# A change to a kernel

A Trainium2 kernel in raw Bass. Each change is traced through the code before it is run; then its result is given, and at the end why.

## The inputs

From the reference program:

~~~python
kernel_name = 'mk_sandwich_d1_jaxref_r4_17c95f'
~~~

The reference program's inputs, by name, type and shape:

~~~text
L0_attn_hidden_states: float32 [2, 2048, 256]
L0_attn_Wq: float32 [256, 256]
L0_attn_bq: float32 [256]
L0_attn_Wk: float32 [256, 256]
L0_attn_bk: float32 [256]
L0_attn_Wv: float32 [256, 256]
L0_attn_bv: float32 [256]
L0_attn_Wo: float32 [768, 256]
L0_attn_bo: float32 [256]
L0_attn_Wg: float32 [256, 3]
L0_attn_bg: float32 [3]
L0_attn_Wc: float32 [1024, 256]
L0_attn_bc: float32 [256]
L0_attn_Ws: float32 [256, 1]
L0_attn_bs: float32 [1]
L0_ffn_wqkv: float32 [2, 256, 1536]
L0_ffn_q_scale: float32 [2, 64]
L0_ffn_k_scale: float32 [2, 64]
L0_ffn_wo: float32 [2, 512, 256]
L0_ffn_ln_g: float32 [2, 256]
L0_ffn_ln_b: float32 [2, 256]
L0_ffn_w1: float32 [2, 256, 1364]
L0_ffn_b1: float32 [2, 1364]
L0_ffn_w2: float32 [2, 682, 256]
L0_ffn_b2: float32 [2, 256]
~~~

## The kernel

This version passes the check below. Parts that the changes do not touch are left out, as marked.

~~~python
from contextlib import ExitStack
import numpy as np
import concourse.bass as bass
from concourse import mybir
ALU = mybir.AluOpType
ACT = mybir.ActivationFunctionType
F32 = mybir.dt.float32
F32R = mybir.dt.float32r
AX_X = mybir.AxisListType.X
P = 128
B, N, D = 2, 2048, 256
DC = D // P
NB = B * N // P
BPB = N // P
GB = 4
NG = NB // GB
GPB = NG // B
GT = GB * P
RATIO, SEL, WIN = 4, 128, 64
NCOMP = N // RATIO
SCALE = 0.25
WK = WIN + WIN // 2
ROUNDS = SEL // 8
DEPTH, HEADS, DH = 2, 8, 64
INNER = HEADS * DH
QK_SCALE = 8.0
HID = 682
FC = 6
FW = 114
BIG = 1e30
MARK = -3.4e38
def fw(j):
    return min(FW, HID - j * FW)
def hs_slot(t):
    return t + t // BPB
def build(nc, x0, Wq, bq, Wk, bk, Wv, bv, Wo, bo, Wg, bg, Wc, bc, Ws, bs,
          wqkv, q_scale, k_scale, wo, ln_g, ln_b, w1, b1, w2, b2, rope_base, out):
    with ExitStack() as ctx:
        base = [(nc.sbuf_base + 63) // 64 * 64]
        def place(name, shape, dt=F32):
            size = 4 * int(np.prod(shape[1:]))
            at = base[0]
            base[0] += (size + 31) // 32 * 32
            assert base[0] <= nc.sbuf_top, (name, base[0])
            return nc.alloc_sbuf_tensor_at(name, shape, dt, offset=at)
        def sem(name):
            return ctx.enter_context(nc.semaphore(name))
        x_sb = place("x_sb", [P, NB, D])
        hs_attn = place("hs_attn", [P, NB + B, P])
        hs_ffn = place("hs_ffn", [P, NB + B, P])
# ... lines 51 to 81 left out
        qT = place("qT", [P, HEADS // 2, 2, P])
        kT = place("kT", [P, HEADS // 2, 2, P])
        v_sb = place("v_sb", [P, 2, INNER])
        prob = place("prob", [P, 6, 2, P])
        neg_max = place("neg_max", [P, HEADS])
        psums = place("psums", [P, HEADS])
        pinv = place("pinv", [P, HEADS])
        pT = place("pT", [P, 2, 4 * P])
        oT = place("oT", [P, INNER // P, P])
        base[0] = rope_at
        hn = place("hn", [P, GB, D])
        h_full = place("h_full", [P, DC, GT])
        gelu_sb = place("gelu_sb", [P, 2, GT])
        act_full = place("act_full", [P, 2, GT])
        base[0] = work_base
        h_hi = place("h_hi", [P, 2, DC, GT], F32R)
        h_lo = place("h_lo", [P, 2, DC, GT], F32R)
        act_hi = place("act_hi", [P, 3, GT], F32R)
        act_lo = place("act_lo", [P, 3, GT], F32R)
        bst = place("bst", [P, GB, 2, 6])
        mv = place("mv", [P, GB, 2])
        rstd = place("rstd", [P, GB])
        base[0] = work_base
        f_x1 = place("f_x1", [P, 2, GB, D])
        f_y = place("f_y", [P, 2, GB, D])
        f_bst = place("f_bst", [P, GB, 6])
        f_mv = place("f_mv", [P, 2, GB, 2])
        f_rstd = place("f_rstd", [P, 2, GB])
        base[0] = stage0_base
        xnT = place("xnT", [P, DC, B * N])
        wq_sb = place("wq_sb", [P, DC, D])
        wk_sb = place("wk_sb", [P, DC, D])
        wv_sb = place("wv_sb", [P, DC, D])
        wc_sb = place("wc_sb", [P, RATIO * DC, D])
        wo3_sb = place("wo3_sb", [P, 3 * DC, D])
        wsg_sb = place("wsg_sb", [P, DC, 36])
        bsg_sb = place("bsg_sb", [P, 1])
        bqkc_sb = place("bqkc_sb", [P, 3, DC])
        bv_bc = place("bv_bc", [P, D])
        bo_bc = place("bo_bc", [P, D])
        rows = place("rows", [64, N])
        left = place("left", [64, N])
        place_row = place("place_row", [64, N])
        top8 = place("top8", [64, 8])
        iota1 = place("iota1", [P, P])
        turned = raw[:, 2, 0:BPB * 64].rearrange("p (c n) -> p c n", n=64)
        gate = place("gate", [P, BPB, B, 3])
        gsum = place("gsum", [P, BPB, B])
        mask_win = place("mask_win", [P, WK])
        after_const = base[0]
        x_in = place("x_in", [P, 2, GB, D])
        xn_st = place("xn_st", [P, GB, D])
        l_bst = place("l_bst", [P, GB, 6])
        l_mv = place("l_mv", [P, GB, 2])
        l_rstd = place("l_rstd", [P, GB])
        x0_in = x_in[:].rearrange("p a b d -> p (a b) d")
        m_bst = place("m_bst", [P, 6])
        m_mv = place("m_mv", [P, 2, 2])
        m_t = place("m_t", [P, 6])
        m_scale = place("m_scale", [P, 2])
        f_bst1 = place("f_bst1", [P, 6])
        f_mv1 = place("f_mv1", [P, 2])
        f_r = place("f_r", [P, 1])
        xw = place("xw", [P, DC, WK])
        qTw = place("qTw", [P, DC, 2, WIN])
        kTw = place("kTw", [P, DC, WK])
        vw = place("vw", [P, D])
        pw = place("pw", [P, WK])
        w_max = place("w_max", [P, 4])
        pTw = place("pTw", [P, P])
        cTw = place("cTw", [P, DC, P])
        base[0] = after_const
        tokT = place("tokT", [P, DC, NCOMP])
        qTc = place("qTc", [P, DC, NCOMP])
        kTc = place("kTc", [P, DC, NCOMP])
        vc = place("vc", [P, NCOMP // P, D])
        pc = place("pc", [P, NCOMP])
        pTc = place("pTc", [P, NCOMP // P, NCOMP])
        c_max = place("c_max", [P, 4])
        sel_m = place("sel_m", [P, 2, P])
        cT = place("cT", [P, DC, B * NCOMP + B * P])
        bank = ctx.enter_context(nc.psum_tensor("bank", [P, 8, 512], F32))
        x1_dram = nc.dram_tensor("x1_scratch", [NB, P, D], F32, kind="Internal").ap()
        consts_ready = sem("consts_ready")
        phase_done = sem("phase_done")
        waited = sem("waited")
        def settle(eng):
            eng.sem_inc(waited, 1)
        def end_phase(eng, n):
            eng.drain().then_inc(phase_done, 1)
            eng.wait_ge(phase_done, 5 * n)
            settle(eng)
        w_loaded = sem("w_loaded")
        w_small = sem("w_small")
        x_loaded = [sem("x_loaded0"), sem("x_loaded1")]
        l_stats = sem("l_stats")
        l_stat_step = sem("l_stat_step")
        l_eps = sem("l_eps")
        l_rs = sem("l_rs")
        l_norm = sem("l_norm")
        l_copied = sem("l_copied")
        x0_loaded = sem("x0_loaded")
        m_stats = sem("m_stats")
        m_aggr = sem("m_aggr")
        m_step = sem("m_step")
        m_scaled = sem("m_scaled")
        m_norm = sem("m_norm")
        x1_made = sem("x1_made")
        x1_stats = sem("x1_stats")
        x1_aggr = sem("x1_aggr")
        x1_step = sem("x1_step")
        x1_root = sem("x1_root")
        x_made = sem("x_made")
        xnT_ps = sem("xnT_ps")
        xnT_ready = sem("xnT_ready")
        rows_zero = sem("rows_zero")
        rows_ps = sem("rows_ps")
# ... lines 199 to 321 left out
        def group_of(dram, g):
            return dram[bass.ds(g * GB, GB), :, :].rearrange("t p d -> p t d")
        def col(v):
            return v.rearrange("(c p) -> p c", p=P)
        def row_bc(v):
            return v.rearrange("(o n) -> o n", o=1).broadcast_to([P, v.shape[0]])
        NLOAD = 10
        JOBS = [(NCOMP, 0, 0, 0), (NCOMP, 1, NCOMP, 4), (P, 0, B * NCOMP, 8), (P, 1, B * NCOMP + P, 9)]
# ... lines 330 to 332 left out
        def _(sp):
# ... lines 334 to 359 left out
            with sp.Fori(0, NG // 2) as u:
                for i in range(2):
                    g = u * 2 + i
                    sp.wait_ge(x_made, (g + 1) * GB)
                    sp.dma_start(group_of(x1_dram, g), x_in[:, i]).then_inc(x1_stored, 16)
                    sp.dma_start(hs_attn[1:P, bass.ds(g * GB + g // GPB, GB), :],
                                 x_sb[0:P - 1, bass.ds(g * GB, GB), P:D]).then_inc(hs_moved, 16)
                    sp.dma_start(hs_attn[0:1, bass.ds(g * GB + g // GPB + 1, GB), :],
                                 x_sb[P - 1:P, bass.ds(g * GB, GB), P:D]).then_inc(hs_moved, 16)
                    sp.wait_ge(x1_stored, 16 * (g + 1))
                    sp.wait_ge(x0_loaded, 16 * (g + 2))
# ... lines 371 to 374 left out
            with sp.Fori(0, DEPTH) as lay:
# ... lines 376 to 391 left out
                with sp.Fori(0, NB) as t:
                    sp.wait_ge(x_attn, lay * NB + t + 1)
                    sp.dma_start(hs_ffn[1:P, t + t // BPB, :], x_sb[0:P - 1, t, P:D]).then_inc(hs_ffn_moved, 16)
                    sp.dma_start(hs_ffn[0:1, t + t // BPB + 1, :], x_sb[P - 1:P, t, P:D]).then_inc(hs_ffn_moved, 16)
                sp.wait_ge(hs_ffn_moved, 32 * NB * (lay + 1))
                settle(sp)
# ... lines 398 to 402 left out
                with sp.Fori(0, NG) as g:
                    sp.wait_ge(x_ffn, (lay * NG + g + 1) * 2)
                    sp.dma_start(hs_attn[1:P, bass.ds(g * GB + g // GPB, GB), :],
                                 x_sb[0:P - 1, bass.ds(g * GB, GB), P:D]).then_inc(hs_attn_moved, 16)
                    sp.dma_start(hs_attn[0:1, bass.ds(g * GB + g // GPB + 1, GB), :],
                                 x_sb[P - 1:P, bass.ds(g * GB, GB), P:D]).then_inc(hs_attn_moved, 16)
                sp.wait_ge(hs_attn_moved, 32 * NG * (lay + 1))
                settle(sp)
# ... lines 411 to 417 left out
                    g = u * 2 + i
                    sp.wait_ge(f_sum, g + 1)
                    sp.dma_start(group_of(out_b, g), f_y[:, i]).then_inc(out_stored[i], 16)
                    sp.dma_start(f_x1[:, i], group_of(x1_dram, (g + 2) % NG)).then_inc(f_x1_loaded[i], 16)
            for i in range(2):
                sp.wait_ge(out_stored[i], 16 * (NG // 2))
                sp.wait_ge(f_x1_loaded[i], 16 * (NG // 2 + 1))
        @block.gpsimd
        def _(pool):
            step = [0]
            pool.memset(ident[:], 0.0).then_inc(sc_made, 1)
            pool.memset(mask_tab[:, 0], BIG).then_inc(sc_made, 1)
            pool.memset(mask_tab[:, 1], 0.0).then_inc(sc_made, 1)
            pool.memset(mask_even[:], 0.0).then_inc(sc_made, 1)
            pool.memset(mask_win[:], 0.0).then_inc(sc_made, 1)
            pool.memset(neg_half[:], -0.5).then_inc(sc_made, 1)
            pool.memset(hs_attn[:], 0.0).then_inc(sc_made, 1)
            pool.memset(hs_ffn[:], 0.0).then_inc(sc_made, 1)
            pool.memset(rows[:], 0.0).then_inc(rows_zero, 1)
            pool.memset(wsg_sb[:], 0.0).then_inc(rows_zero, 1)
            pool.memset(warm[:], 1.0).then_inc(sc_made, 1)
            pool.iota(iota1[:], pattern=[[1, P]], base=1, channel_multiplier=0,
                      allow_small_or_imprecise_dtypes=True).then_inc(sc_made, 1)
            pool.wait_ge(sc_made, 10)
            pool.affine_select(out=ident[:], in_=ident[:], compare_op=ALU.not_equal, fill=1.0, base=0,
                               pattern=[[-1, P]], channel_multiplier=1).then_inc(sc_made, 1)
            pool.affine_select(out=mask_tab[:, 1], in_=mask_tab[:, 1], compare_op=ALU.is_ge, fill=BIG, base=0,
                               pattern=[[1, P]], channel_multiplier=-1).then_inc(sc_made, 1)
            pool.affine_select(out=mask_even[:, 0], in_=mask_even[:, 0], compare_op=ALU.is_ge, fill=BIG, base=0,
                               pattern=[[-1, P]], channel_multiplier=1).then_inc(sc_made, 1)
            pool.wait_ge(sc_made, 13)
            pool.affine_select(out=mask_win[0:WIN], in_=mask_win[0:WIN], compare_op=ALU.is_gt, fill=-BIG, base=WIN,
                               pattern=[[-1, WK]], channel_multiplier=0).then_inc(sc_made, 1)
            pool.wait_ge(sc_made, 14)
            pool.affine_select(out=mask_win[WIN:P], in_=mask_win[WIN:P], compare_op=ALU.is_ge, fill=-BIG, base=-WIN // 2,
                               pattern=[[1, WK]], channel_multiplier=0).then_inc(sc_made, 1)
            pool.wait_ge(sc_made, 15)
            pool.tensor_copy(mask_odd[:, 0], mask_tab[:, 1]).then_inc(sc_made, 1)
            pool.tensor_copy(mask_odd[:, 1], mask_even[:, 0]).then_inc(sc_made, 1)
            pool.wait_ge(sc_made, 17)
            pool.tensor_copy(mask_even[:, 1], mask_tab[:, 1]).then_inc(consts_ready, 1)
            def inverse_root(var, out_ap, eps, ready, n_ready, stepped, n_step, done, width):
                pool.wait_ge(ready, n_ready)
                settle(pool)
                pool.tensor_scalar(out_ap, var, eps, None, ALU.add).then_inc(stepped, 1)
                pool.wait_ge(stepped, n_step)
                settle(pool)
                pool.tensor_tensor(out_ap, out_ap, neg_half[:, 0:width], ALU.pow).then_inc(done, 1)
            with pool.Fori(0, NG) as g:
                inverse_root(l_mv[:, :, 1], l_rstd[:], 1e-5, l_stats, (g + 1) * GB, l_eps, g + 1, l_rs, GB)
            end_phase(pool, 1)
            end_phase(pool, 2)
            def add_bias(j):
                pool.tensor_tensor(x_sb[:, j, :], x_sb[:, j, :], bo_bc[:], ALU.add).then_inc(bo_added, 1)
            def double_norm_scale(b):
                pool.wait_ge(m_aggr, b + 1)
                settle(pool)
                var = m_mv[:, b % 2, 1:2]
                pool.tensor_scalar(m_t[:, 0:1], var, 0.25, 1e-6, ALU.mult, ALU.add).then_inc(m_step, 1)
                pool.tensor_scalar(m_t[:, 1:2], var, 0.25, None, ALU.mult).then_inc(m_step, 1)
                pool.wait_ge(m_step, 7 * b + 2)
                pool.tensor_tensor(m_t[:, 0:1], m_t[:, 0:1], neg_half[:, 0:1], ALU.pow).then_inc(m_step, 1)
                pool.wait_ge(m_step, 7 * b + 3)
                pool.tensor_tensor(m_t[:, 2:3], m_t[:, 1:2], m_t[:, 0:1], ALU.mult).then_inc(m_step, 1)
                pool.wait_ge(m_step, 7 * b + 4)
                pool.tensor_tensor(m_t[:, 3:4], m_t[:, 2:3], m_t[:, 0:1], ALU.mult).then_inc(m_step, 1)
                pool.wait_ge(m_step, 7 * b + 5)
                settle(pool)
                pool.tensor_scalar(m_t[:, 4:5], m_t[:, 3:4], 1e-5, 4.0, ALU.add, ALU.mult).then_inc(m_step, 1)
                pool.wait_ge(m_step, 7 * b + 6)
                pool.tensor_tensor(m_t[:, 5:6], m_t[:, 4:5], neg_half[:, 0:1], ALU.pow).then_inc(m_step, 1)
                pool.wait_ge(m_step, 7 * b + 7)
                pool.tensor_tensor(m_scale[:, bass.ds(b % 2, 1)], m_t[:, 5:6], m_t[:, 0:1], ALU.mult).then_inc(m_scaled, 1)
            def x1_norm_root(b):
                inverse_root(f_mv1[:, 1:2], f_r[:], 1e-5, x1_aggr, b + 1, x1_step, b + 1, x1_root, 1)
            add_bias(0)
            add_bias(1)
            double_norm_scale(0)
            with pool.Fori(0, NB - 2) as b:
                x1_norm_root(b)
                double_norm_scale(b + 1)
                add_bias(b + 2)
            x1_norm_root(NB - 2)
            double_norm_scale(NB - 1)
            x1_norm_root(NB - 1)
            end_phase(pool, 3)
            with pool.Fori(0, DEPTH) as lay:
                pool.wait_ge(small_loaded, 64 * (lay + 1))
                settle(pool)
                pool.tensor_scalar(sc_x[:, 0, 0], qk_sc[:, 0], -QK_SCALE, None, ALU.mult).then_inc(sc_made, 1)
                pool.tensor_copy(sc_x[:, 0, 1], qk_sc[:, 1]).then_inc(sc_made, 1)
                for i, s in ((0, QK_SCALE), (1, -1.0)):
                    pool.tensor_scalar(sc_x[:, 1, i, 0:32], qk_sc[:, i, 32:64], s, None, ALU.mult).then_inc(sc_made, 1)
                    pool.tensor_scalar(sc_x[:, 1, i, 32:64], qk_sc[:, i, 0:32], -s, None, ALU.mult).then_inc(sc_made, 1)
                pool.wait_ge(sc_made, 17 + 6 * (lay + 1))
                cs = raw[:, 2, 0:BPB * 64].rearrange("p (t k d) -> p t k d", t=BPB, k=2)
                sn = rope[:, :, 0, 0, :].rearrange("p t (k d) -> p t k d", k=2)
                for i in range(2):
                    for h in range(2):
                        pool.tensor_tensor(rope[:, :, 1, i, 32 * h:32 * h + 32], sn[:, :, i, :],
                                           sc_x[:, 1, i, 32 * h:32 * h + 32][:, None, :].broadcast_to([P, BPB, 32]),
                                           ALU.mult).then_inc(rope_made, 1)
                pool.wait_ge(rope_made, 8 * lay + 4)
                for i in range(2):
                    for h in range(2):
                        pool.tensor_tensor(rope[:, :, 0, i, 32 * h:32 * h + 32], cs[:, :, i, :],
                                           sc_x[:, 0, i, 32 * h:32 * h + 32][:, None, :].broadcast_to([P, BPB, 32]),
                                           ALU.mult).then_inc(rope_made, 1)
                end_phase(pool, 4 + 4 * lay)
                def stage_h(t):
                    pool.tensor_copy(h_in[:, 0], x_sb[:, t, 0:P]).then_inc(h_staged, 1)
                    pool.tensor_copy(h_in[:, 1], hs_attn[:, t + t // BPB, :]).then_inc(h_staged, 1)
                def front(f):
                    pool.wait_ge(ss_floor, f + 1)
                    settle(pool)
                    pool.tensor_tensor(rnorm[:], sumsq[:], neg_half[:], ALU.pow).then_inc(r_ready, 1)
                    pool.wait_ge(rotated, 3 * f + 3)
                    pool.tensor_tensor(qk_cos[:, 0], qk_cos[:, 0], qk_sin[:, 0], ALU.add).then_inc(zq_ready, 1)
                f0 = lay * (NB + 1)
                stage_h(0)
                pool.tensor_copy(mask_even[:, 1], mask_tab[:, 0]).then_inc(mask_set, 1)
                front(f0)
                for t in (1, 2):
                    pool.wait_ge(hT_ps, f0 + lay + t)
                    settle(pool)
                    stage_h(t)
                with pool.Fori(0, NB // 2) as u:
                    for i in range(2):
                        t = u * 2 + i
                        if i == 0:
# ... lines 548 to 557 left out
                def norm_lo(n, half):
                    for c in range(DC):
                        pool.wait_ge(nT_full, 2 * n + c + 1)
                        pool.wait_ge(nT_hi, 2 * n + c + 1)
                        settle(pool)
                        pool.tensor_tensor(h_lo[:, half, c], h_full[:, c], h_hi[:, half, c], ALU.subtract).then_inc(nT_lo, 1)
                n0 = lay * (NG + 1)
                inverse_root(mv[:, :, 1], rstd[:], 1e-5, n_aggr, (n0 + 1) * GB, n_eps, n0 + 1, n_rs, GB)
                norm_lo(n0, 0)
                with pool.Fori(0, NG // 2) as u:
                    for i in range(2):
# ... lines 569 to 571 left out
                        settle(pool)
                        pool.tensor_tensor(x_sb[:, bass.ds(g * GB, GB), :], x_sb[:, bass.ds(g * GB, GB), :],
                                           b2_sb[:, None, :].broadcast_to([P, GB, D]), ALU.add).then_inc(b2_added, 1)
                        for j in range(FC):
# ... lines 576 to 581 left out
                            w = fw(j)
                            pool.tensor_tensor(act_lo[0:w, j % 3], act_full[0:w, j % 2], act_hi[0:w, j % 3], ALU.subtract).then_inc(act_lo_ready, 1)
                        norm_lo(n0 + g + 1, 1 - i)
                end_phase(pool, 7 + 4 * lay)
# ... lines 586 to 590 left out
        def _(act):
            act.wait_ge(consts_ready, 1)
            act.activation(warm[:], warm[:], ACT.Exp).then_inc(gate_exp, 1)
            for b in range(B):
                with act.Fori(0, GPB) as gg:
                    g = gg + b * GPB
                    for c in range(DC):
                        act.wait_ge(xnT_ps, 2 * g + c + 1)
                        settle(act)
                        act.activation(xnT[:, c, bass.ds(g * GT, GT)], bank[:, c], ACT.Copy).then_inc(xnT_ready, 1)
                    act.wait_ge(rows_zero, 2)
                    act.wait_ge(w_small, 16 * 8)
                    act.wait_ge(rows_ps, g + 1)
                    settle(act)
                    act.activation(rows[32 * b:32 * b + 4, bass.ds(gg * GT, GT)], bank[32 * b:32 * b + 4, 2],
                                   ACT.Identity, bias=bsg_sb[32 * b:32 * b + 4, :]).then_inc(rows_ready, 1)
            end_phase(act, 1)
# ... lines 608 to 630 left out
            def token(j):
                return (j % NB) // BPB * N + (j % BPB) * WIN
            def win_front(j):
                if type(j) is not int or j:
                    act.wait_ge(win_v_ps, j)
                settle(act)
                act.activation(xw[:], xnT[:, :, bass.ds(token(j), WK)], ACT.Copy).then_inc(win_x, 1)
            def win_qk(j):
                act.wait_ge(win_q_ps, j + 1)
                if type(j) is not int or j:
                    act.wait_ge(win_s, j)
                for m in range(DC):
                    for w in range(2):
                        act.activation(qTw[:, m, w, :], bank[:, 0, m * WK + w * WIN // 2:m * WK + w * WIN // 2 + WIN],
                                       ACT.Identity, bias=bqkc_sb[:, 0, m:m + 1]).then_inc(win_q, 1)
                act.wait_ge(win_k_ps, j + 1)
                for m in range(DC):
                    act.activation(kTw[:, m], bank[:, 1, m * WK:(m + 1) * WK],
                                   ACT.Identity, bias=bqkc_sb[:, 1, m:m + 1]).then_inc(win_k, 1)
            def win_exp(j):
                act.wait_ge(win_m, j + 1)
                act.activation(pw[:], pw[:], ACT.Exp, bias=w_max[:, 0:1], scale=-1.0,
                               accum_out=w_max[:, 2:3]).then_inc(win_e, 1)
# ... lines 654 to 673 left out
                def hi(g):
                    act.wait_ge(hT_ps, g + 1)
                    act.activation(hT_hi[:], bank[:, 5, 0:2 * P].rearrange("p (c t) -> p c t", c=DC), ACT.Copy).then_inc(hT_hi_ready, 1)
                def square(f):
                    act.wait_ge(qk_raw, f + 1)
                    act.activation(qk_sq[:], bank[:, 0:2], ACT.Square).then_inc(squares, 1)
                def q_out(f):
                    act.wait_ge(qT_ps, f + 1)
                    act.activation(qT[DH:P, :, 1, :], bank[DH:P, 0].rearrange("p (c t) -> p c t", t=P), ACT.Copy).then_inc(q_odd, 1)
                def v_out(f, half):
                    act.wait_ge(v_raw, f + 1)
                    act.activation(v_sb[:, half], bank[:, 2], ACT.Copy).then_inc(v_ready, 1)
                def exponent(k, h):
                    act.wait_ge(masked, HEADS * k + 2 * lay + h + 1)
                    act.activation(prob[:, h % 6], prob[:, h % 6], ACT.Exp, bias=neg_max[:, h:h + 1], scale=-1.0,
                                   accum_out=psums[:, h:h + 1]).then_inc(exped, 1)
                def weigh_odd(k, h):
                    act.wait_ge(inverted, HEADS * k + h + 1)
                    act.activation(prob[:, h % 6], prob[:, h % 6], ACT.Copy, scale=pinv[:, h:h + 1]).then_inc(p_odd, 1)
                def probs_out(k, j):
                    act.wait_ge(pt_ps, 4 * k + j + 1)
                    if j >= 2:
                        act.wait_ge(pv_done, 4 * k + j - 1)
                    act.activation(pT[:, j % 2], bank[:, 5 + j % 2], ACT.Copy).then_inc(pt_ready, 1)
# ... lines 698 to 737 left out
                def norm_hi(n, half):
                    for c in range(DC):
                        act.wait_ge(nT_ps, n + 1)
                        act.activation(h_hi[:, half, c], bank[:, 6 + c], ACT.Identity, bias=ln_gb[:, 1, c:c + 1],
                                       scale=ln_gb[:, 0, c:c + 1]).then_inc(nT_hi, 1)
# ... lines 743 to 758 left out
        def _(pe):
            pe.wait_ge(consts_ready, 1)
            pe.wait_ge(w_small, 16 * 8)
            for b in range(B):
                with pe.Fori(0, GPB) as gg:
                    g = gg + b * GPB
                    pe.wait_ge(l_norm, (g + 1) * GB)
                    for c in range(DC):
                        if c == 0:
                            pe.wait_ge(xnT_ready, 2 * g)
                        for i in range(GB):
                            tr = pe.transpose(bank[:, c, i * P:(i + 1) * P], xn_st[:, i, c * P:(c + 1) * P], ident[:])
                        tr.then_inc(xnT_ps, 1)
                    pe.wait_ge(xnT_ready, 2 * g + 2)
                    pe.wait_ge(rows_ready, g)
                    for c in range(DC):
                        mm = pe.matmul(bank[0:36, 2], wsg_sb[:, c], xnT[:, c, bass.ds(g * GT, GT)],
                                       start=(c == 0), stop=(c == DC - 1))
                    mm.then_inc(rows_ps, 1)
# ... lines 778 to 812 left out
            for job, (T, b, at, n0) in enumerate(JOBS):
# ... lines 814 to 824 left out
                else:
# ... lines 826 to 832 left out
                    for c in range(BPB):
                        n = b * BPB + c
                        pe.wait_ge(sel_made, n + 1)
                        for m in range(DC):
                            mm = pe.matmul(bank[:, m, 0:P], x_sb[:, n, m * P:(m + 1) * P], sel_m[:, n % 2], start=(c == 0), stop=(c == BPB - 1))
                        mm.then_inc(sel_used, 1)
                    pe.drain().then_inc(tok_ps, 1)
# ... lines 840 to 855 left out
            def token(j):
                return (j % NB) // BPB * N + (j % BPB) * WIN
            def win_qk(j):
                for i, w_sb in enumerate((wq_sb, wk_sb)):
                    for m in range(DC):
                        for c in range(DC):
                            mm = pe.matmul(bank[:, i, m * WK:(m + 1) * WK], w_sb[:, c, m * P:(m + 1) * P], xnT[:, c, bass.ds(token(j), WK)],
                                           start=(c == 0), stop=(c == DC - 1))
                    mm.then_inc((win_q_ps, win_k_ps)[i], 1)
            def win_values(j, c):
                if c == 0:
                    pe.wait_ge(win_x, j + 1)
                    if type(j) is not int or j:
                        pe.wait_ge(win_v, j)
                mm = pe.matmul(bank[0:WK, 2, 0:D], xw[:, c], wv_sb[:, c], start=(c == 0), stop=(c == DC - 1))
                if c == DC - 1:
                    mm.then_inc(win_v_ps, 1)
            def win_scores(j):
                pe.wait_ge(win_q, 4 * j + 4)
                pe.wait_ge(win_k, 2 * j + 2)
                for m in range(DC):
                    mm = pe.matmul(bank[:, 3, 0:WK], qTw[:, m].rearrange("p a b -> p (a b)"), kTw[:, m], start=(m == 0), stop=(m == DC - 1))
                mm.then_inc(win_s, 1)
# ... lines 879 to 902 left out
                def transposes(g):
                    pe.wait_ge(h_staged, 2 * (g + lay) + 2)
                    for c in range(DC):
                        tr = pe.transpose(bank[:, 5, c * P:(c + 1) * P], h_in[:, c], ident[:])
                    tr.then_inc(hT_ps, 1)
# ... lines 908 to 922 left out
                def turn_qk(f):
                    for n, (which, done) in enumerate(((1, kT_ps), (0, qT_ps))):
                        pe.wait_ge(qk_ready, 2 * f + n + 1)
                        for c in range(HEADS // 2):
                            tr = pe.transpose(bank[:, which, c * P:(c + 1) * P], qk_cos[:, which, c * P:(c + 1) * P], ident[:])
                        tr.then_inc(done, 1)
                def scores(k, j):
                    if j >= 2:
                        pe.wait_ge(masked, HEADS * k + 2 * lay + 2 * j - 2)
                    for e in range(2):
                        mm = pe.matmul(bank[:, 3 + j % 2, e * 2 * P:(e + 1) * 2 * P], qT[:, j, e],
                                       kT[:, j].rearrange("p a b -> p (a b)"), start=True, stop=True)
                    mm.then_inc(s_ready, 1)
                def project_out(k, c):
                    mm = pe.matmul(bank[:, 6, 0:D], oT[:, c], wo_sb[:, c], start=(c == 0), stop=(c == INNER // P - 1))
                    if c == INNER // P - 1:
                        mm.then_inc(wo_ps, 1)
                def turn_probs(k, j):
                    if j == 1:
                        pe.wait_ge(x_attn, k)
                    if j >= 2:
                        pe.wait_ge(pt_ready, 4 * k + j - 1)
                    for h in (2 * j, 2 * j + 1):
                        pe.wait_ge((p_even, p_odd)[h % 2], HEADS // 2 * k + j + 1)
                        for c in range(2):
                            tr = pe.transpose(bank[:, 5 + j % 2, ((h % 2) * 2 + c) * P:((h % 2) * 2 + c + 1) * P], prob[:, h % 6, c], ident[:])
                    tr.then_inc(pt_ps, 1)
                def values(k, j):
                    pe.wait_ge(pt_ready, 4 * k + j + 1)
                    for c in range(2):
                        for e in range(2):
                            h = 2 * j + e
                            mm = pe.matmul(bank[e * DH:(e + 1) * DH, 7, j * P:(j + 1) * P], v_sb[:, c, h * DH:(h + 1) * DH],
                                           pT[:, j % 2, (e * 2 + c) * P:(e * 2 + c + 1) * P], start=(c == 0), stop=(c == 1))
                    mm.then_inc(pv_done, 1)
# ... lines 958 to 1002 left out
                def turn_norm(n):
                    pe.wait_ge(n_norm, 8 * (n + 1))
                    for c in range(DC):
                        for i in range(GB):
                            tr = pe.transpose(bank[:, 6 + c, i * P:(i + 1) * P], hn[:, i, c * P:(c + 1) * P], ident[:])
                    tr.then_inc(nT_ps, 1)
# ... lines 1009 to 1021 left out
                def down(k, j):
                    w = fw(j)
                    pe.wait_ge(act_lo_ready, FC * k + j + 1)
                    if j == 0:
                        pe.wait_ge(x_ffn, 2 * k)
                    for i in range(GB):
                        to = bank[:, 4 + i // 2, (i % 2) * D:(i % 2 + 1) * D]
                        tok = slice(i * P, (i + 1) * P)
                        pe.matmul(to, act_hi[0:w, j % 3, tok], w2_hi[0:w, j], start=(j == 0 and i % 2 == 0), stop=False, skip_group_check=True)
                        pe.matmul(to, act_hi[0:w, j % 3, tok], w2_lo[0:w, j], start=False, stop=False, skip_group_check=True)
                        mm = pe.matmul(to, act_lo[0:w, j % 3, tok], w2_hi[0:w, j], start=False, stop=(j == FC - 1), skip_group_check=True)
                    mm.then_inc(w2_used, 1)
# ... lines 1034 to 1049 left out
        def _(dve):
            dve.wait_ge(consts_ready, 1)
            with dve.Fori(0, NG // 2) as u:
                for i in range(2):
# ... lines 1054 to 1060 left out
                    for b in range(GB):
                        dve.bn_aggr(l_mv[:, b], l_bst[:, b]).then_inc(l_stats, 1)
                    dve.wait_ge(l_rs, g + 1)
                    dve.wait_ge(xnT_ps, 2 * g)
                    for b in range(GB):
                        dve.tensor_scalar(xn_st[:, b], x_in[:, i, b], l_mv[:, b, 0:1], l_rstd[:, b:b + 1],
                                          ALU.subtract, ALU.mult).then_inc(l_norm, 1)
                    dve.wait_ge(l_norm, (g + 1) * GB)
                    dve.tensor_copy(x_sb[:, bass.ds(g * GB, GB), :], xn_st[:]).then_inc(l_copied, 1)
            end_phase(dve, 1)
            dve.wait_ge(row_t_ps, 1)
# ... lines 1072 to 1083 left out
            dve.wait_ge(gate_step, 5)
            dve.tensor_tensor(gate[:], gate[:], gsum[:, :, :, None].broadcast_to([P, BPB, B, 3]), ALU.mult).then_inc(gates_ready, 1)
            dve.wait_ge(gates_ready, 1)
            dve.wait_ge(w_loaded, 16 * NLOAD)
            def topk_round(r):
                dve.wait_ge(topk_step, 2 * r + 1)
                dve.max(top8[:], left[:]).then_inc(topk_step, 1)
                dve.wait_ge(topk_step, 2 * r + 2)
                dve.match_replace(left[:], top8[:], left[:], MARK).then_inc(topk_step, 1)
            rounds = 0
            for job, (T, b, at, n0) in enumerate(JOBS):
# ... lines 1095 to 1098 left out
                elif b == 0:
# ... lines 1100 to 1106 left out
                    dve.wait_ge(topk_step, 2 * ROUNDS + 3)
                    dve.tensor_tensor(place_row[:], place_row[:], left[:], ALU.mult).then_inc(topk_step, 1)
                    dve.wait_ge(pos_ps, 1)
                    dve.tensor_copy(turned, bank[:, 6:8].rearrange("p a (c n) -> p (a c) n", n=64)).then_inc(pos_ready, 1)
                    dve.wait_ge(pos_ready, 1)
                if T != NCOMP:
                    for c in range(BPB):
                        n = b * BPB + c
                        if n >= 2:
                            dve.wait_ge(sel_used, n - 1)
                        dve.tensor_scalar(sel_m[:, n % 2], iota1[:], turned[:, c, 32 * b:32 * b + 1], None, ALU.is_equal).then_inc(sel_made, 1)
                dve.wait_ge(com_v_ps, job + 1)
                dve.tensor_tensor(vc[:, 0:T // P], bank[:, 0:2].rearrange("p a (k d) -> p (a k) d", d=D)[:, 0:T // P],
                                  bv_bc[:, None, :].broadcast_to([P, T // P, D]), ALU.add).then_inc(com_v, 1)
                for qb in range(T // P):
                    n = n0 + qb
                    if T == NCOMP and rounds < ROUNDS - 1:
                        topk_round(rounds)
                        rounds += 1
                    dve.wait_ge(com_s, n + 1)
                    dve.tensor_reduce(c_max[:, 0:1], bank[:, 6, 0:T], AX_X, ALU.max).then_inc(com_m, 1)
                    dve.wait_ge(com_m, n + 1)
                    dve.tensor_scalar(c_max[:, 1:2], c_max[:, 0:1], -SCALE, None, ALU.mult).then_inc(com_nm, 1)
                    dve.wait_ge(com_e, n + 1)
                    dve.reciprocal(c_max[:, 3:4], c_max[:, 2:3]).then_inc(com_f, 1)
                    dve.wait_ge(com_f, 2 * n + 1)
                    which = 0 if T == NCOMP else 1
                    dve.tensor_tensor(c_max[:, 3:4], c_max[:, 3:4], gate[:, qb, b, which:which + 1], ALU.mult).then_inc(com_f, 1)
                    dve.wait_ge(com_f, 2 * n + 2)
                    dve.tensor_scalar(pc[:, 0:T], pc[:, 0:T], c_max[:, 3:4], None, ALU.mult).then_inc(com_p, 1)
            for n in range(B * (NCOMP // P)):
                b, qb = divmod(n, NCOMP // P)
                dve.wait_ge(com_o, n + 1)
                dve.tensor_tensor(x_sb[:, b * BPB + qb], bank[:, 6, 0:D], x_sb[:, b * BPB + qb], ALU.add).then_inc(com_add, 1)
            end_phase(dve, 2)
            def win_values(j):
                dve.wait_ge(win_v_ps, j + 1)
                if type(j) is not int or j:
                    dve.wait_ge(win_c_ps, j)
                dve.tensor_tensor(vw[0:WK, :], bank[0:WK, 2, 0:D], bv_bc[0:WK, :], ALU.add).then_inc(win_v, 1)
            def win_hide(j):
                dve.wait_ge(win_s, j + 1)
                if type(j) is not int or j:
                    dve.wait_ge(win_pt_ps, j)
                settle(dve)
                dve.tensor_tensor_reduce(pw[:], bank[:, 3, 0:WK], mask_win[:], -SCALE, 3e38, ALU.add, ALU.min, w_max[:, 0:1]).then_inc(win_m, 1)
            def win_inverse(j):
                dve.wait_ge(win_e, j + 1)
                dve.reciprocal(w_max[:, 1:2], w_max[:, 2:3]).then_inc(win_f, 1)
                dve.wait_ge(win_f, 2 * j + 1)
                dve.tensor_tensor(w_max[:, 3:4], w_max[:, 1:2], gate[:, j % BPB, (j % NB) // BPB, 2:3], ALU.mult).then_inc(win_f, 1)
            def win_weigh(j):
                dve.wait_ge(win_f, 2 * j + 2)
                dve.tensor_scalar(pw[:], pw[:], w_max[:, 3:4], None, ALU.mult).then_inc(win_p, 1)
            def win_add_up(j):
                dve.wait_ge(win_o, j + 1)
                dve.wait_ge(bo_added, j + 1)
                dve.tensor_tensor(x_sb[:, j, :], bank[:, 6, 0:D], x_sb[:, j, :], ALU.add).then_inc(win_add, 1)
            def sum_stats(b):
                dve.wait_ge(win_add, b + 1)
                dve.bn_stats(m_bst[:], x_sb[:, b, :]).then_inc(m_stats, 1)
            def sum_moments(b):
                dve.wait_ge(m_stats, b + 1)
                settle(dve)
                dve.bn_aggr(m_mv[:, b % 2], m_bst[:]).then_inc(m_aggr, 1)
            def make_x1(b):
                dve.wait_ge(m_scaled, b + 1)
                dve.tensor_scalar(xn_st[:, 0], x_sb[:, b, :], m_mv[:, b % 2, 0:1], m_scale[:, bass.ds(b % 2, 1)], ALU.subtract, ALU.mult).then_inc(m_norm, 1)
                dve.wait_ge(m_norm, b + 1)
                dve.wait_ge(x0_loaded, 16 * (b // GB + 1))
                x1 = x0_in[:, b % (2 * GB), :]
                dve.tensor_tensor(x1, x1, xn_st[:, 0], ALU.add).then_inc(x1_made, 1)
                dve.wait_ge(x1_made, b + 1)
                dve.bn_stats(f_bst1[:], x1).then_inc(x1_stats, 1)
                dve.wait_ge(x1_stats, b + 1)
                settle(dve)
                dve.bn_aggr(f_mv1[:], f_bst1[:]).then_inc(x1_aggr, 1)
            def norm_x1(b):
                dve.wait_ge(x1_root, b + 1)
                dve.tensor_scalar(x_sb[:, b, :], x0_in[:, b % (2 * GB), :], f_mv1[:, 0:1], f_r[:], ALU.subtract, ALU.mult).then_inc(x_made, 1)
            def window_step(j, done):
                if done >= 2:
                    make_x1(j - 2)
                win_values(j + 1)
                win_hide(j + 1)
                if done >= 1:
                    sum_stats(j - 1)
                win_inverse(j + 1)
                if done >= 1:
                    sum_moments(j - 1)
                win_weigh(j + 1)
                if done >= 2:
                    norm_x1(j - 2)
                win_add_up(j)
            win_values(0)
            win_hide(0)
            win_inverse(0)
            win_weigh(0)
            window_step(0, 0)
            window_step(1, 1)
            with dve.Fori(2, NB) as j:
                window_step(j, 2)
            sum_stats(NB - 1)
            sum_moments(NB - 1)
            for b in (NB - 2, NB - 1):
                make_x1(b)
                norm_x1(b)
            end_phase(dve, 3)
            with dve.Fori(0, DEPTH) as lay:
                for c in range(DC):
                    dve.wait_ge(split_hi, 6 * lay + c + 1)
                    dve.tensor_tensor(wqkv_lo[:, c], raw[:, c], wqkv_hi[:, c], ALU.subtract).then_inc(split_lo, 1)
                dve.memset(qT[:], 0.0).then_inc(kv_zero, 1)
                dve.memset(kT[:, :, 1], 0.0).then_inc(kv_zero, 1)
                dve.memset(v_sb[:, 1], 0.0).then_inc(kv_zero, 1)
                end_phase(dve, 4 + 4 * lay)
                def lo(g):
                    dve.wait_ge(hT_hi_ready, g + 1)
                    dve.tensor_tensor(hT_lo[:], bank[:, 5, 0:2 * P].rearrange("p (c t) -> p c t", c=DC), hT_hi[:], ALU.subtract).then_inc(hT_lo_ready, 1)
                def cosines(f, t):
                    dve.wait_ge(squares, f + 1)
                    dve.tensor_tensor(qk_cos[:].rearrange("p a (h d) -> p a h d", d=DH),
                                      bank[:, 0:2].rearrange("p a (h d) -> p a h d", d=DH),
                                      rope[:, t % BPB, 0][:, :, None, :].broadcast_to([P, 2, HEADS, DH]), ALU.mult).then_inc(rotated, 1)
                def sines(t, which):
                    dve.tensor_tensor(qk_sin[:, which].rearrange("p (h a d) -> p h a d", a=2, d=DH // 2),
                                      bank[:, which].rearrange("p (h a d) -> p h a d", a=2, d=DH // 2)[:, :, ::-1, :],
                                      rope[:, t % BPB, 1, which].rearrange("p (a d) -> p a d", a=2)[:, None, :, :].broadcast_to([P, HEADS, 2, DH // 2]),
                                      ALU.mult).then_inc(rotated, 1)
                def sums(f):
                    dve.wait_ge(squares, f + 1)
                    dve.tensor_reduce(sumsq[:], qk_sq[:].rearrange("p a (h d) -> p (a h) d", d=DH), AX_X, ALU.add).then_inc(ss_ready, 1)
                def floor_sums(f):
                    dve.wait_ge(ss_ready, f + 1)
                    settle(dve)
                    dve.tensor_scalar(sumsq[:], sumsq[:], 1e-24, None, ALU.max).then_inc(ss_floor, 1)
                def add_k(f):
                    dve.wait_ge(rotated, 3 * f + 2)
                    dve.tensor_tensor(qk_cos[:, 1], qk_cos[:, 1], qk_sin[:, 1], ALU.add).then_inc(zk_ready, 1)
                def normalise(f, which):
                    dve.wait_ge(r_ready, f + 1)
                    dve.wait_ge((zq_ready, zk_ready)[which], f + 1)
                    z = qk_cos[:, which].rearrange("p (h d) -> p h d", d=DH)
                    dve.tensor_tensor(z, z, rnorm[:, which * HEADS:(which + 1) * HEADS, None].broadcast_to([P, HEADS, DH]), ALU.mult).then_inc(qk_ready, 1)
                def k_out(f, half):
                    dve.wait_ge(kT_ps, f + 1)
                    dve.tensor_copy(kT[:, :, half], bank[:, 1].rearrange("p (c t) -> p c t", t=P)).then_inc(kT_ready, 1)
                    dve.wait_ge(qT_ps, f + 1)
                    dve.tensor_copy(qT[0:DH, :, 0], bank[0:DH, 0].rearrange("p (c t) -> p c t", t=P)).then_inc(q_even, 1)
                f0 = lay * (NB + 1)
                def hide(i, k, h):
                    mask = (mask_even, mask_odd)[i]
                    dve.wait_ge(s_ready, 4 * k + lay + h // 2 + 1)
                    if h >= 6:
                        dve.wait_ge(pt_ps, 4 * k + 1)
                    settle(dve)
                    dve.tensor_tensor_reduce(prob[:, h % 6].rearrange("p a b -> p (a b)"), bank[:, 3 + (h // 2) % 2, (h % 2) * 2 * P:(h % 2 + 1) * 2 * P],
                                             mask[:].rearrange("p a b -> p (a b)"), 1.0, 3e38, ALU.add, ALU.min, neg_max[:, h:h + 1]).then_inc(masked, 1)
                lo(f0 + lay)
                cosines(f0, 0)
                sums(f0)
                floor_sums(f0)
                sines(0, 1)
                sines(0, 0)
# ... lines 1271 to 1278 left out
                with dve.Fori(0, NB // 2) as u:
                    for i in range(2):
# ... lines 1281 to 1283 left out
                        def weigh(h):
                            for e in range(2):
                                dve.wait_ge(exped, HEADS * k + h + e + 1)
                                dve.reciprocal(pinv[:, h + e:h + e + 1], psums[:, h + e:h + e + 1]).then_inc(inverted, 1)
                            dve.wait_ge(inverted, HEADS * k + h + 1)
                            dve.tensor_scalar(prob[:, h % 6], prob[:, h % 6], pinv[:, h:h + 1], None, ALU.mult).then_inc(p_even, 1)
                        hide(i, k, 2)
                        hide(i, k, 3)
# ... lines 1292 to 1313 left out
                        dve.wait_ge(wo_ps, k + 1)
                        dve.tensor_tensor(x_sb[:, t, :], bank[:, 6, 0:D], x_sb[:, t, :], ALU.add).then_inc(x_attn, 1)
                end_phase(dve, 5 + 4 * lay)
                for c in range(DC):
                    dve.wait_ge(split_hi, 6 * lay + 2 + c + 1)
                    dve.tensor_tensor(w1_lo[:, c], raw[:, c, 0:2 * HID], w1_hi[:, c], ALU.subtract).then_inc(split_lo, 1)
                raw_w2 = raw[:, 2, :].rearrange("p (c n) -> p c n", n=D)
                dve.wait_ge(split_hi, 6 * lay + 6)
                dve.tensor_tensor(w2_lo[0:FW, 0:FC - 1], raw_w2[0:FW, 0:FC - 1], w2_hi[0:FW, 0:FC - 1], ALU.subtract).then_inc(split_lo, 1)
                dve.tensor_tensor(w2_lo[0:fw(FC - 1), FC - 1], raw_w2[0:fw(FC - 1), FC - 1], w2_hi[0:fw(FC - 1), FC - 1], ALU.subtract).then_inc(split_lo, 1)
                end_phase(dve, 6 + 4 * lay)
                def norm_stats(n, g):
                    for b in range(GB):
                        t = g * GB + b
                        dve.bn_stats(bst[:, b, 0], x_sb[:, t, 0:P]).then_inc(n_stats, 1)
                        dve.bn_stats(bst[:, b, 1], hs_ffn[:, t + t // BPB, :]).then_inc(n_stats, 1)
                    dve.wait_ge(n_stats, 2 * GB * (n + 1))
                    settle(dve)
                    for b in range(GB):
                        dve.bn_aggr(mv[:, b], bst[:, b].rearrange("p a s -> p (a s)")).then_inc(n_aggr, 1)
                def norm_apply(n, g):
                    dve.wait_ge(n_rs, n + 1)
                    dve.wait_ge(nT_ps, n)
                    settle(dve)
                    for b in range(GB):
                        t = g * GB + b
                        for c, src in enumerate((x_sb[:, t, 0:P], hs_ffn[:, t + t // BPB, :])):
                            dve.tensor_scalar(hn[:, b, c * P:(c + 1) * P], src, mv[:, b, 0:1], rstd[:, b:b + 1],
                                              ALU.subtract, ALU.mult).then_inc(n_norm, 1)
                def norm_full(n):
                    dve.wait_ge(nT_lo, 2 * n)
                    for c in range(DC):
                        dve.wait_ge(nT_hi, 2 * n + c + 1)
                        dve.tensor_scalar(h_full[:, c], bank[:, 6 + c], ln_gb[:, 0, c:c + 1], ln_gb[:, 1, c:c + 1], ALU.mult, ALU.add).then_inc(nT_full, 1)
                n0 = lay * (NG + 1)
                dve.wait_ge(wo_loaded, 16 * 8 * (lay + 1))
# ... lines 1350 to 1352 left out
                with dve.Fori(0, NG // 2) as u:
                    for i in range(2):
# ... lines 1355 to 1357 left out
                        for j in range(FC):
# ... lines 1359 to 1363 left out
                            dve.scalar_tensor_tensor(out=act_full[0:w, j % 2], in0=bank[0:w, 2 + j % 2], scalar=b1_sb[0:w, 0, j:j + 1],
                                                     in1=gelu_sb[0:w, j % 2], op0=ALU.add, op1=ALU.mult).then_inc(act_ready, 1)
                            if j >= 3:
                                dve.wait_ge(w2_used, FC * k + j - 2)
# ... lines 1368 to 1377 left out
                        for h in range(2):
                            xs = x_sb[:, bass.ds(g * GB + 2 * h, 2), :]
                            dve.tensor_tensor(xs, bank[:, 4 + h].rearrange("p (b d) -> p b d", d=D), xs, ALU.add).then_inc(x_ffn, 1)
                end_phase(dve, 7 + 4 * lay)
            with dve.Fori(0, NG // 2) as u:
                for i in range(2):
                    g = u * 2 + i
                    for b in range(GB):
                        dve.bn_stats(f_bst[:, b], x_sb[:, g * GB + b, :]).then_inc(f_step, 1)
                    dve.wait_ge(f_step, (g + 1) * GB)
                    settle(dve)
                    for b in range(GB):
                        dve.bn_aggr(f_mv[:, i, b], f_bst[:, b]).then_inc(f_stats, 1)
                    dve.wait_ge(f_rs, g + 1)
                    dve.wait_ge(out_stored[i], 16 * u)
                    settle(dve)
                    for b in range(GB):
                        dve.tensor_scalar(f_y[:, i, b], x_sb[:, g * GB + b, :], f_mv[:, i, b, 0:1], f_rstd[:, i, b:b + 1], ALU.subtract, ALU.mult).then_inc(f_norm, 1)
                    dve.wait_ge(f_norm, (g + 1) * GB)
                    dve.wait_ge(f_x1_loaded[i], 16 * (u + 1))
                    dve.tensor_tensor(f_y[:, i], f_y[:, i], f_x1[:, i], ALU.add).then_inc(f_sum, 1)
_INS = ["L0_attn_hidden_states", "L0_attn_Wq", "L0_attn_bq", "L0_attn_Wk", "L0_attn_bk", "L0_attn_Wv", "L0_attn_bv", "L0_attn_Wo",
        "L0_attn_bo", "L0_attn_Wg", "L0_attn_bg", "L0_attn_Wc", "L0_attn_bc", "L0_attn_Ws", "L0_attn_bs", "L0_ffn_wqkv",
        "L0_ffn_q_scale", "L0_ffn_k_scale", "L0_ffn_wo", "L0_ffn_ln_g", "L0_ffn_ln_b", "L0_ffn_w1", "L0_ffn_b1", "L0_ffn_w2", "L0_ffn_b2"]
def rope_constants():
    half = np.arange(0, DH, 2, dtype=np.float32)
    inv_freq = (1.0 / 10000.0 ** (half / DH)).astype(np.float32)
    t = np.arange(N, dtype=np.float32)
    freqs = (t[:, None] * inv_freq[None, :]).astype(np.float32).astype(np.float64)
    base = (half + 0.4 * DH).astype(np.float64) / (1.4 * DH)
    scale = base[None, :] ** (((t - N // 2) / 64.0).astype(np.float64))[:, None]
    tab = np.stack([np.stack([f(freqs) * scale, f(freqs) / scale], 1) for f in (np.cos, np.sin)])
    tab = tab.reshape(2, BPB, P, 2, DH // 2).transpose(2, 0, 1, 3, 4)
    return np.ascontiguousarray(tab.reshape(P, 2, BPB * 64)).astype(np.float32)
def kernel(**inputs):
# ... lines 1413 to 1416 left out
    for name in _INS:
        a = np.ascontiguousarray(inputs[name])
        arrays[f"in_{name}"] = a
        args.append(nc.dram_tensor(f"in_{name}", a.shape, mybir.dt.from_np(a.dtype), kind="ExternalInput").ap())
    arrays["rope_base"] = rope_constants()
    args.append(nc.dram_tensor("rope_base", arrays["rope_base"].shape, F32, kind="ExternalInput").ap())
    args.append(nc.dram_tensor("out", (B, N, D), F32, kind="ExternalOutput").ap())
# ... lines 1424 to 1427 left out
~~~

## The check

Each version is built for the chip and then run in the instruction-level simulator with its race detector on. The run must end, and the outputs must be finite and agree with the reference within bounds. A version can fail by a data race, a semaphore race, a deadlock, NaN or inf, wrong values, a read of memory that it has not written, or a refusal by the build. The simulator fills memory that was never written with NaN and refuses most reads of bytes that still belong to an earlier tile.

## Change 1, to the kernel above

~~~diff
--- before.py
+++ after.py
@@ -136,9 +136,9 @@
         l_rstd = place("l_rstd", [P, GB])
         x0_in = x_in[:].rearrange("p a b d -> p (a b) d")
         m_bst = place("m_bst", [P, 6])
-        m_mv = place("m_mv", [P, 2, 2])
+        m_mv = place("m_mv", [P, 2])
         m_t = place("m_t", [P, 6])
-        m_scale = place("m_scale", [P, 2])
+        m_scale = place("m_scale", [P, 1])
         f_bst1 = place("f_bst1", [P, 6])
         f_mv1 = place("f_mv1", [P, 2])
         f_r = place("f_r", [P, 1])
@@ -472,7 +472,7 @@
             def double_norm_scale(b):
                 pool.wait_ge(m_aggr, b + 1)
                 settle(pool)
-                var = m_mv[:, b % 2, 1:2]
+                var = m_mv[:, 1:2]
                 pool.tensor_scalar(m_t[:, 0:1], var, 0.25, 1e-6, ALU.mult, ALU.add).then_inc(m_step, 1)
                 pool.tensor_scalar(m_t[:, 1:2], var, 0.25, None, ALU.mult).then_inc(m_step, 1)
                 pool.wait_ge(m_step, 7 * b + 2)
@@ -487,7 +487,7 @@
                 pool.wait_ge(m_step, 7 * b + 6)
                 pool.tensor_tensor(m_t[:, 5:6], m_t[:, 4:5], neg_half[:, 0:1], ALU.pow).then_inc(m_step, 1)
                 pool.wait_ge(m_step, 7 * b + 7)
-                pool.tensor_tensor(m_scale[:, bass.ds(b % 2, 1)], m_t[:, 5:6], m_t[:, 0:1], ALU.mult).then_inc(m_scaled, 1)
+                pool.tensor_tensor(m_scale[:], m_t[:, 5:6], m_t[:, 0:1], ALU.mult).then_inc(m_scaled, 1)
             def x1_norm_root(b):
                 inverse_root(f_mv1[:, 1:2], f_r[:], 1e-5, x1_aggr, b + 1, x1_step, b + 1, x1_root, 1)
             add_bias(0)
@@ -1164,19 +1164,21 @@
                 dve.tensor_tensor(x_sb[:, j, :], bank[:, 6, 0:D], x_sb[:, j, :], ALU.add).then_inc(win_add, 1)
             def sum_stats(b):
                 dve.wait_ge(win_add, b + 1)
+                settle(dve)
                 dve.bn_stats(m_bst[:], x_sb[:, b, :]).then_inc(m_stats, 1)
             def sum_moments(b):
                 dve.wait_ge(m_stats, b + 1)
                 settle(dve)
-                dve.bn_aggr(m_mv[:, b % 2], m_bst[:]).then_inc(m_aggr, 1)
+                dve.bn_aggr(m_mv[:], m_bst[:]).then_inc(m_aggr, 1)
             def make_x1(b):
                 dve.wait_ge(m_scaled, b + 1)
-                dve.tensor_scalar(xn_st[:, 0], x_sb[:, b, :], m_mv[:, b % 2, 0:1], m_scale[:, bass.ds(b % 2, 1)], ALU.subtract, ALU.mult).then_inc(m_norm, 1)
+                dve.tensor_scalar(xn_st[:, 0], x_sb[:, b, :], m_mv[:, 0:1], m_scale[:], ALU.subtract, ALU.mult).then_inc(m_norm, 1)
                 dve.wait_ge(m_norm, b + 1)
                 dve.wait_ge(x0_loaded, 16 * (b // GB + 1))
                 x1 = x0_in[:, b % (2 * GB), :]
                 dve.tensor_tensor(x1, x1, xn_st[:, 0], ALU.add).then_inc(x1_made, 1)
                 dve.wait_ge(x1_made, b + 1)
+                settle(dve)
                 dve.bn_stats(f_bst1[:], x1).then_inc(x1_stats, 1)
                 dve.wait_ge(x1_stats, b + 1)
                 settle(dve)
~~~

### Trace

1. Hunks in order.
- Placement: `m_mv` goes from [P,2,2] to [P,2], and `m_scale` from [P,2] to [P,1]. Two-deep buffers become single.
- Pool `double_norm_scale(b)`: `var` now reads `m_mv[:, 1:2]`, and the last multiply writes `m_scale[:]`.
- DVE `sum_stats`: a `settle(dve)` is added after the `win_add` wait.
- DVE `sum_moments`: `bn_aggr` writes `m_mv[:]`.
- DVE `make_x1`: reads `m_mv[:, 0:1]` and `m_scale[:]`, and gains a `settle(dve)` before `bn_stats(f_bst1)`.

2. Space and shapes. `place` rounds to 32 bytes: m_mv was 16 bytes and becomes 8, m_scale was 8 and becomes 4. Each still takes 32, so no address moves. `bn_aggr(m_mv[:], m_bst[:])` writes [P,2] from [P,6], the same form as `bn_aggr(f_mv1[:], f_bst1[:])`. `m_scale[:]` is [P,1], legal as a pointer scalar like `f_r[:]`. Nothing is refused here.

3. The settles. `settle` is `eng.sem_inc(waited, 1)`. No printed line waits on `waited`, so no count is disturbed. The added ones stand between a wait and a `bn_stats`, the same form as `settle(dve)` before `bn_aggr`. They are sequencer work and change no data.

4. DVE order in `window_step(j, 2)`: make_x1(j-2), win_values(j+1), win_hide(j+1), sum_stats(j-1), win_inverse(j+1), sum_moments(j-1), win_weigh(j+1), norm_x1(j-2), win_add_up(j). So `m_mv` for tile j-2 is read at the start of step j, and `m_mv` for j-1 is written later in the same step.

First trips:
- Step 0, done=0: only window work and win_add_up(0).
- Step 1, done=1: sum_stats(0), sum_moments(0), m_aggr = 1.
- Step 2: make_x1(0) needs m_scaled >= 1, then sum_stats(1) and sum_moments(1), m_aggr = 2.
- Step 3: make_x1(1), then sum_moments(2).

Values are therefore consumed before overwrite through step 31, where make_x1(29) precedes sum_moments(30).

5. Does `bn_aggr` for b+1 race with Pool's read of `m_mv` for b? Pool's two reads are the tensor_scalar instructions of m_step 7b+1 and 7b+2. They come before m_scaled reaches b+1, and Pool waits `m_step >= 7b+2` before continuing. DVE's `make_x1(b)` waits `m_scaled >= b+1` ahead of `sum_moments(b+1)` in the loop. That write is ordered after Pool's read.

6. Does `bn_aggr` for b+1 race with make_x1(b)'s own read, both on DVE? After that tensor_scalar DVE waits `m_norm >= b+1`, so the read has completed. Closed inside the loop.

7. Does Pool's write of `m_scale` for b+1 race with DVE's read in make_x1(b)? Pool enters double_norm_scale(b+1) on `m_aggr >= b+2`, which comes from sum_moments(b+1). In the loop that is issued after the `m_norm >= b+1` wait in make_x1(b). Pool in addition runs x1_norm_root(b) first, which waits `x1_aggr >= b+1`. Closed.

8. The tail has a different order. After the loop (last j = NB-1 = 31):
- Step 31: make_x1(29), sum_stats(30), sum_moments(30) gives m_aggr = 31, norm_x1(29), win_add_up(31).
- Then `sum_stats(NB - 1)` and `sum_moments(NB - 1)` run, that is sum_moments(31), which writes `m_mv`.
- Only then `for b in (NB - 2, NB - 1): make_x1(b)`, that is make_x1(30), which reads `m_mv[:, 0:1]`.

Before the change slot 30%2=0 held tile 30 and slot 1 held tile 31. Now both use one slot, and sum_moments(31) overwrites the mean of tile 30 before make_x1(30) reads it.

9. Is there a wait in the tail that makes Pool finish reading tile 30's variance before the overwrite? sum_stats(31) waits `win_add >= 32`; sum_moments(31) waits `m_stats >= 32`. Both are DVE's own increments, neither comes from Pool. The last Pool condition DVE met is in norm_x1(29), `x1_root >= 30`, and `bo_added >= 32` in win_add_up(31).

On Pool, the loop runs b = 0..29: x1_norm_root(b), double_norm_scale(b+1), add_bias(b+2). Trip b=29 is x1_norm_root(29), double_norm_scale(30), add_bias(31).

10. So `bo_added >= 32` comes from add_bias(31), issued after double_norm_scale(30). In that function Pool waits `m_step >= 7*30+2` and onward to `7*30+7`, so both reads of `m_mv` for tile 30 had completed before add_bias(31) was issued. DVE's win_add_up(31) waits for that increment, and sum_moments(31) follows. Pool's read of tile 30 is ordered before the overwrite: no race there, and tile 30's scale is computed from its own variance.

11. And `m_scale` in the tail? Pool after the loop: x1_norm_root(30) waits `x1_aggr >= 31`, set by make_x1(30) after its m_norm wait; only then double_norm_scale(31) writes `m_scale`. So make_x1(30) reads tile 30's scale safely. No deadlock: make_x1(30) needs m_scaled >= 31, already produced; make_x1(31) needs m_scaled >= 32, which follows x1_norm_root(30), whose input make_x1(30) supplies.

12. DVE's own order: does sum_moments(31)'s write reach memory before make_x1(30) reads `m_mv`? Between them stands only `m_scaled >= 31`, which is already met, so no wait is on m_aggr >= 32. The Trainium skill's VectorE page says the DRAIN does not make a same-engine read-after-write safe: a [P,1] statistic used as the next op's scalar operand is read stale with no semaphore. Here `bn_aggr` writes m_mv and the very next DVE compute instruction reads `m_mv[:, 0:1]` as a pointer scalar, unordered. This is a race the detector can see, because `m_scaled >= 31` was incremented by Pool before `bn_aggr` 31 was issued.

13. In the passing code the same adjacency touched different slots: bn_aggr wrote slot 1, make_x1(30) read slot 0, and make_x1(31) waited on m_scaled 32, behind m_aggr 32. So the overlap is new. Whatever order lands, the value is either stale (correct by luck) or the mean of tile 31 for tile 30 (wrong).

14. Weighing. Loop, space and counts hold. The tail holds one certain fault: bn_aggr(31) and make_x1(30)'s read of `m_mv` with no wait between, plus a logically wrong mean for tile 30. With the race detector on, the unordered write and read of the same bytes are met at that instruction, ahead of the output comparison. A data race is forecast; wrong values would be next if the pair were treated as ordered.

Verdict before the run: it fails with a data race (chance of passing: 3 in 100).

### Result

The version failed with a data race.

~~~text
RaceCondition: Single-core race (core 0)
READ(m_mv_130) without proper synchronization with prior op WRITE(m_mv_130) which is DVE instruction #686, but this READ is only synchronized with DVE instructions through #685.
Prior Instruction I-3799 : DVE BNStatsAggregate out=[dt.float32@m_mv_130_set:[[2, 128], [1, 2]]] in=[dt.float32@m_bst_129_set:[[6, 128], [1, 6]]]  update:S[m_aggr]++1
Current Instruction I-3801 : DVE TensorScalarPtr wait:S[m_scaled]>=31 out=[dt.float32@xn_st_125_set:[[1024, 128], [1, 256]]] in=[dt.float32@x_sb_49_set+7680:[[8192, 128], [1, 256]], dt.float32@m_mv_130_set:[[2, 128], [1, 1]], dt.float32@m_scale_132_set:[[1, 128], [1, 1]]] op0=AluOpType.subtract reverse0=False op1=AluOpType.mult reverse1=False apply_transpose=False is_tensor_scalar_addr=False is_scalar_tensor_tensor=False is_tensor_tensor_scan=False negate_second_output=False  update:S[m_norm]++1
~~~

## Trying a fix

Steps 8 and 12 found this: I-3799 is the `bn_aggr` of `sum_moments(31)`, and I-3801 is the `tensor_scalar` of `make_x1(30)`, whose `m_scaled` >= 31 does not cover DVE #686. With one slot, the tail must consume tile 30 before that write, as the loop order does.

~~~diff
--- before.py
+++ after.py
@@ -1209,9 +1209,10 @@
             with dve.Fori(2, NB) as j:
                 window_step(j, 2)
+            make_x1(NB - 2)
             sum_stats(NB - 1)
             sum_moments(NB - 1)
-            for b in (NB - 2, NB - 1):
-                make_x1(b)
-                norm_x1(b)
+            norm_x1(NB - 2)
+            make_x1(NB - 1)
+            norm_x1(NB - 1)
             end_phase(dve, 3)
             with dve.Fori(0, DEPTH) as lay:
~~~

`make_x1(30)` now reads tile 30's mean, and its `m_norm` >= 31 wait precedes the write of `sum_moments(31)`. Pool's reads end before `m_scaled` reaches 31. No deadlock appears: `make_x1(30)` supplies `x1_aggr` = 31, and `make_x1(31)` waits for Pool's scale after `m_aggr` = 32. Counts and space stay unchanged. The remaining risk is a hidden fault beyond the first report, which is small because the tail follows the loop's order. Chance of passing: 94 in 100.

The patched version passed the check.

The run confirms that the reordered tail passes with `m_mv` and `m_scale` both single; the patched version was not run on a chip. The patch cures the fault: tile 30 is consumed before its mean is overwritten, so the program differs and not only the check's view of it. It keeps all of change 1. It gives up the tail order in which tile 31's statistics could be issued before `make_x1(30)` waited for Pool's scale.

## Why change 1 failed

The rule that decides the case is in the message: a wait covers a write only if its count is ordered after that write. The count for tile 30's scale follows tile 30's aggregate, not tile 31's. The Trainium skill's VectorE page agrees that a same-engine read-after-write needs ordering. Before the change, the two slots of `m_mv` protected these lines, tile 30 in slot 0 and tile 31 in slot 1.

Harm on a chip is unclear: a stale read would give tile 30 its right mean by luck, as that page's adjacent measurements suggest, while a landed write would give it tile 31's mean. Not run on a chip.

The trace in hindsight. Steps 8 and 12 decided it. Steps 10 and 11 hold on recount: `bo_added` reaches 32 with `add_bias(31)`, issued after `double_norm_scale(30)`, and `m_step` takes seven increments per tile. The wrong mean that step 14 named second is absent from the patched version too, since tile 30 is consumed before the overwrite. The result does not settle which mean the unordered read would return.

To carry over. When a two-slot buffer is cut to one, trace the code after the loop separately: a tail that produces the next tile's value before consuming the last one needs the second slot, and a wait tied to the older tile does not order the newer write.
